# A change to a kernel

A Trainium2 kernel in raw Bass. Each change is traced through the code before it is run; then its result is given, and at the end why.

## The inputs

From the reference program:

~~~python
kernel_name = 'mk_gnn_ffn_d2_gnn_r32_921f54'
~~~

The reference program's inputs, by name, type and shape:

~~~text
x: float32 [3125, 256]
src: int32 [50000]
dst: int32 [50000]
edge_type_8: int32 [50000]
node_type_4: int32 [3125]
L0_gnn_W_qkv: float32 [256, 768]
L0_gnn_b_qkv: float32 [768]
L0_gnn_W_out: float32 [256, 256]
L0_gnn_b_out: float32 [256]
L0_ffn_gamma: float32 [256]
L0_ffn_beta: float32 [256]
L0_ffn_Wr: float32 [256, 8]
L0_ffn_br: float32 [8]
L0_ffn_W1: float32 [8, 256, 512]
L0_ffn_b1: float32 [8, 512]
L0_ffn_W2: float32 [8, 512, 256]
L0_ffn_b2: float32 [8, 256]
L1_gnn_k_linears: float32 [4, 256, 256]
L1_gnn_q_linears: float32 [4, 256, 256]
L1_gnn_v_linears: float32 [4, 256, 256]
L1_gnn_a_linears: float32 [4, 256, 256]
L1_gnn_relation_att: float32 [8, 4, 64, 64]
L1_gnn_relation_msg: float32 [8, 4, 64, 64]
L1_gnn_relation_pri: float32 [8, 4]
L1_gnn_skip: float32 [4]
L1_ffn_W_gat: float32 [256, 16]
L1_ffn_att_src: float32 [4, 4]
L1_ffn_att_dst: float32 [4, 4]
L1_ffn_b_gat: float32 [16]
L1_ffn_ln_gamma: float32 [16]
L1_ffn_ln_beta: float32 [16]
L1_ffn_W1: float32 [4, 256, 512]
L1_ffn_b1: float32 [4, 512]
L1_ffn_W2: float32 [4, 512, 256]
L1_ffn_b2: float32 [4, 256]
L1_ffn_edge_index: int32 [2, 32768]
~~~

## The kernel

This version passes the check below. Parts that the changes do not touch are left out, as marked.

~~~python
from contextlib import ExitStack, contextmanager
import numpy as np
import concourse.bass as bass
from concourse import mybir
P = 128
N, D = 3125, 256
NT = 25
NP = NT * P
GROUP = 5
E0 = 50000
ET = 392
ETP = 400
# ... lines 13 to 15 left out
SP_ = 512
U = 16
Q = 4
S = U // Q
# ... lines 20 to 25 stand in the diff
ALU = mybir.AluOpType
ACT = mybir.ActivationFunctionType
AX = mybir.AxisListType.X
F32, I32, BF = mybir.dt.float32, mybir.dt.int32, mybir.dt.bfloat16
class Chain:
    def __init__(self, eng, sem, start=0, base=None):
        self.eng, self.sem, self.n, self.base = eng, sem, start, base
    def mark(self, ins):
        ins.then_inc(self.sem, 1)
        self.n += 1
    def sync(self):
        self.eng.wait_ge(self.sem, self.n if self.base is None else self.base + self.n)
    def __call__(self, ins):
        self.mark(ins)
        self.sync()
# ... lines 41 to 45 left out
    def sem(self, name):
        self.nsem += 1
        self.sems.append(self.nc.alloc_semaphore(name=f"{name}_{self.nsem}"))
        return self.sems[-1]
    @contextmanager
    def block(self):
        with self.nc.Block() as block:
            yield block
        self.nc.clear_and_free_semaphores(self.sems)
        self.nc.all_engine_barrier()
        self.sems = []
    def sb(self, ctx, name, shape, dt=F32):
        self.nsem += 1
        return ctx.enter_context(self.nc.sbuf_tensor(f"{name}_{self.nsem}", shape, dt))
# ... lines 60 to 64 left out
def bc(ap, shape):
    return ap.to_broadcast(list(shape))
# ... lines 67 to 75 left out
    k.mask_pos = k.sb(ctx, "mask_pos", [P, GT], I32)
    k.glo = k.sb(ctx, "glo", [P, GT])
    k.ghi = k.sb(ctx, "ghi", [P, GT])
    k.mean = k.sb(ctx, "mean", [P, NT])
    k.rstd = k.sb(ctx, "rstd", [P, NT])
    k.stats = k.sb(ctx, "stats", [P, NT, 6])
    k.tmp1 = k.sb(ctx, "tmp1", [P, NT])
    k.tmp2 = k.sb(ctx, "tmp2", [P, NT])
    k.eps = k.sb(ctx, "eps", [P, 1])
# ... lines 85 to 87 left out
    k.v_d = k.dram("v_d", [NP, D])
# ... lines 89 to 94 left out
    k.mask_d = k.dram("mask_d", [NP * NP, 1], BF)
# ... lines 96 to 107 left out
def structure(k):
    nc, io = k.nc, k.io
    with ExitStack() as c:
        rows = k.sb(c, "rows", [100, 3, 4, P], I32)
# ... lines 112 to 126 left out
        nt_i = k.sb(c, "nt_i", [P, NP], I32)
        gd_f = k.sb(c, "gd_f", [P, GT])
        gs_f = k.sb(c, "gs_f", [P, GT])
        lo_i = k.sb(c, "lo_i", [P, GT], I32)
        pc = k.ps(c, "pc")
# ... lines 132 to 137 stand in the diff
            def _(sp):
                for j, name in enumerate(("src_rows", "rel_rows", "dst_rows")):
                    sp.dma_start(rows[:, j, :, :], io[name].rearrange("(p c) e -> p c e", c=4)).then_inc(s_load, 16)
                sp.dma_start(dst0[:, :], io["dst_t"]).then_inc(s_load, 16)
                sp.dma_start(nt_i[:, :], row_bc(io["ntype"], P)).then_inc(s_load, 16)
                sp.dma_start(gsrc[:, :], io["gsrc_t"]).then_inc(s_gload, 16)
                sp.dma_start(gdst[:, :], io["gdst_t"]).then_inc(s_gload, 16)
                sp.dma_start(k.x[:, :, :], io["x"].rearrange("(t p) d -> p t d", p=P)).then_inc(s_gload, 16)
# ... lines 146 to 174 left out
            def _(e):
# ... lines 176 to 184 left out
                e.sem_inc(s_rec, 1)
# ... lines 186 to 190 left out
                e.sem_inc(s_cnt, 1)
# ... lines 192 to 205 left out
                done(e.tensor_tensor(brow[:, :], sidx[0:1, 0:SP_], blk[0:1, 0:SP_], ALU.subtract))
                done(e.tensor_copy(k.step_etile[:, LAG:], brow[:, :]))
                done(e.tensor_tensor(sidx[:, SP_:], sidx[:, SP_:], blk[:, SP_:], ALU.subtract))
# ... lines 209 to 214 stand in the diff
                                                got[:, j, 2 * P:3 * P], ALU.mult, ALU.add))
                e.sem_inc(s_loc, 1)
                for j in range(4):
                    e.wait_ge(s_tr, 2 + j)
                    cols = slice(P * j, P * j + P)
                    done(e.tensor_copy(k.step_src[:, cols], pt[j][:, 0:P]))
# ... lines 221 to 227 stand in the diff
                done(e.tensor_copy(k.glo[:, :], lo_i[:, :]))
                done(e.tensor_copy(gd_f[:, :], gdst[:, 0:GT]))
                done(e.tensor_tensor(k.ghi[:, :], gd_f[:, :], k.glo[:, :], ALU.subtract))
                done(e.tensor_scalar(k.ghi[:, :], k.ghi[:, :], 1.0 / P, None, ALU.mult))
                done(e.tensor_copy(gs_f[:, :], gsrc[:, 0:GT]))
                done(e.scalar_tensor_tensor(k.mask_pos[:, :], gd_f[:, :], float(NP), gs_f[:, :], ALU.mult, ALU.add))
            @block.tensor
            def _(pe):
                pe.wait_ge(s_cnt, 1)
                pe.matmul(pc[:, 0:NT - 1], ones[:, :], low[:, :], start=True, stop=True).then_inc(s_tr, 1)
                pe.wait_ge(s_const, 2)
                pe.wait_ge(s_got, 64)
                for j in range(4):
# ... lines 241 to 258 stand in the diff
            done(e.tensor_scalar(k.mean[:, :], k.mean[:, :], 0.5, None, ALU.mult))
            done(e.tensor_tensor(k.tmp1[:, :], me, mo, ALU.subtract))
# ... lines 261 to 275 stand in the diff
    return 0 if j == 0 else 1
def project0(k, qres):
    nc, io = k.nc, k.io
    with ExitStack() as c:
        w = k.sb(c, "wqkv", [P, 2, 3 * D])
        b = k.sb(c, "bqkv", [P, 3 * D])
        xn = k.sb(c, "xn", [P, GROUP, D])
# ... lines 283 to 291 left out
        with k.block() as block:
            @block.sync
            def _(sp):
                sp.dma_start(w[:, :, :], io["W_qkv"].rearrange("(c p) n -> p c n", p=P)).then_inc(s_w, 16)
                sp.dma_start(b[:, :], row_bc(io["b_qkv"], P)).then_inc(s_w, 16)
                with sp.Fori(0, NT // GROUP) as i:
                    for j in range(GROUP):
                        sp.wait_ge(s_out, i * GROUP + j + 1)
                        for n in range(2):
                            sp.dma_start(dst[n][:, bass.ds(i * GROUP + j, 1), :].rearrange("p a b -> p (a b)"),
                                         stage[:, j, n * D:(n + 1) * D]).then_inc(s_sto[j], 16)
                for j in range(GROUP):
                    sp.wait_ge(s_sto[j], 32 * (NT // GROUP))
            @block.vector
            def _(e):
                e.wait_ge(s_w, 32)
                def norm(i, j, first):
# ... lines 309 to 311 left out
                    e.tensor_scalar(xn[:, j, :], tile_of(k.x, t), k.mean[:, bass.ds(t, 1)],
                                    k.rstd[:, bass.ds(t, 1)], ALU.subtract, ALU.mult).then_inc(s_xn, 1)
                def emit(i, j, first):
# ... lines 315 to 318 left out
                    e.tensor_tensor(tile_of(qres, t), pb[j % 2][:, 0:256], b[:, 0:256], ALU.add).then_inc(s_va, 1)
# ... lines 320 to 331 left out
            def _(a):
                def turn(i, first):
                    for j in range(GROUP):
                        t = i * GROUP + j
                        a.wait_ge(s_tr, t + 1)
                        if not first:
                            a.wait_ge(s_mm, t - GROUP + 1)
                        a.activation(xt[:, j, :, :], pt[j % 2][:, 0:256].rearrange("p (c n) -> p c n", c=2),
                                     ACT.Copy).then_inc(s_xt, 1)
                turn(0, True)
                with a.Fori(1, NT // GROUP) as i:
                    turn(i, False)
# ... lines 344 to 375 left out
def edge_scores(k, score, qres, idx_all, k_d, k_rows, heads):
    nc = k.nc
    TURNS = STEPS // U
    with ExitStack() as c:
# ... lines 380 to 384 left out
        idx = k.sb(c, "idx", [P, S, Q], I32)
# ... lines 386 to 392 left out
            def _(g):
                with g.Fori(0, TURNS) as i:
                    for b in range(S):
                        g.wait_ge(s_idx, i * S + b + 1)
                        g.sem_inc(s_let, 1)
                        for r in range(Q):
                            g.indirect_dma_start(kv[:, b, r, :], None, k_d,
                                                 bass.IndirectOffsetOnAxis(idx[:, b, r:r + 1], 0),
                                                 bounds_check=k_rows - 1, oob_is_err=True).then_inc(s_g[b], 16)
            @block.sync
            def _(sp):
                def fetch(n, b):
                    sp.dma_start(loc[:, b, :], row_bc(k.loc_d.rearrange("s e -> (s e)")[bass.ds(n * (Q * P), Q * P)], P)
                                 ).then_inc(s_l[b], 16)
                for b in range(2):
                    fetch(b, b)
                with sp.Fori(1, STEPS // (2 * Q)) as i:
                    for b in range(2):
                        sp.wait_ge(s_hot, i * 2 + b - 1)
                        fetch(i * 2 + b, b)
            @block.tensor
            def _(pe):
                load = registers(k, pe, k.step_block, NT - 1, "node")
                with pe.Fori(0, TURNS) as i:
                    node = load(i * U + LAG)
                    for j in range(S):
                        n, b = i * S + j, j % 2
                        pe.wait_ge(s_hot, n + 1)
                        pe.wait_ge(s_prod, n + 1)
                        for r in range(Q):
                            ins = pe.matmul(pq[b][:, r * D:(r + 1) * D], hot[:, b, r * P:(r + 1) * P],
                                            tile_of(qres, node[j * Q + r]), start=True, stop=True)
                        ins.then_inc(s_q, 1)
# ... lines 426 to 480 left out
def softmax_numerators(k, score, ex, scale, vv, idx, v_d, v_idx, v_rows):
    nc, io = k.nc, k.io
    L = CG * P
    with ExitStack() as c:
# ... lines 485 to 499 left out
        s_key, s_t, s_st, s_v, s_ends, s_e8, s_m8, s_full = [k.sem(x) for x in
# ... lines 501 to 505 left out
        with k.block() as block:
# ... lines 507 to 543 left out
            def _(g):
                g.wait_ge(s_idx, 1)
                for b in range(S):
                    for r in range(Q):
                        g.indirect_dma_start(vv[:, b, r, :], None, v_d,
                                             bass.IndirectOffsetOnAxis(idx[:, b, r:r + 1], 0),
                                             bounds_check=v_rows - 1, oob_is_err=True).then_inc(s_vv, 16)
# ... lines 551 to 571 left out
            def _(e):
                done = Chain(e, s_v)
                e.tensor_copy(idx[:, :, :], v_idx[:, 0:U].rearrange("p (b r) -> p b r", b=S)).then_inc(s_idx, 1)
# ... lines 575 to 581 left out
                e.sem_inc(s_sc, 1)
# ... lines 583 to 594 left out
                e.sem_inc(s_ends, 1)
                done(e.tensor_scalar(far[:, :], keyf, keyf[:, 0:1], -BIG, ALU.not_equal, ALU.mult))
                done(e.tensor_scalar(key[:, :], keyf, keyf[:, L - 1:L], -BIG, ALU.not_equal, ALU.mult))
# ... lines 598 to 600 left out
                done(e.memset(n8[:, :], -BIG))
                done(e.tensor_tensor(n8[:, 1:2 * CH], k8[:, 1:], k8[:, 0:2 * CH - 1], ALU.not_equal))
                done(e.tensor_scalar(n8[:, 1:2 * CH], n8[:, 1:2 * CH], -BIG, None, ALU.mult))
                segment_max((m8[:, :], k8[:, :]), n8, m8, 2 * CH)
                e.sem_inc(s_m8, 1)
                e.wait_ge(s_full, 32)
                done(e.scalar_tensor_tensor(top[:, :], far[:, :], full[:, 0:1], top[:, :], ALU.add, ALU.max))
# ... lines 608 to 614 stand in the diff
    with ExitStack() as c:
        msg = k.sb(c, "msg", [P, 2, Q, W])
        gap = k.sb(c, "gap", [P, 2, Q, P])
        pick = k.sb(c, "pick", [P, 2, Q, P])
        pm = [k.ps(c, f"pm{i}") for i in range(2 * Q)]
# ... lines 620 to 626 stand in the diff
                    for b in range(S):
                        g.wait_ge(s_idx, i * S + b + 1)
                        g.sem_inc(s_let, 1)
                        for r in range(Q):
                            g.indirect_dma_start(vv[:, b, r, :], None, v_d,
                                                 bass.IndirectOffsetOnAxis(idx[:, b, r:r + 1], 0),
                                                 bounds_check=v_rows - 1, oob_is_err=True).then_inc(s_g[b], 16)
            @block.scalar
            def _(a):
                with a.Fori(0, TURNS) as i:
                    for j in range(S):
                        n, b = i * S + j, j % 2
                        a.wait_ge(s_pick, n + 1)
                        for r in range(Q):
                            ins = a.activation(gap[:, b, r, :], k.iota[:, :], ACT.Abs,
                                               bias=k.step_neg[:, bass.ds(n * Q + r, 1)])
                        ins.then_inc(s_gap, 1)
                        a.wait_ge(s_gap, n + 1)
                        a.wait_ge(s_mm, n + 1)
                        a.activation(pick[:, b, :, :], gap[:, b, :, :], ACT.Relu, scale=-1.0, bias=k.one[:, 0:1]
# ... lines 647 to 652 stand in the diff
                e.sem_inc(s_acc, 1)
                e.sem_inc(s_pick, 2)
                def make(n, j, i, first):
                    b = j % 2
                    e.wait_ge(s_mm, n + 1)
                    w = ex[:, bass.ds(n * Q, Q), :]
# ... lines 659 to 661 left out
                    e.tensor_tensor(msg[:, b, :, 0:D].rearrange("p r (h d) -> p r h d", h=heads),
# ... lines 663 to 665 left out
                def next_indices(n, j):
                    e.wait_ge(s_msg, n + 1)
                    e.tensor_copy(idx[:, j, :], v_idx[:, bass.ds(n * Q + S * Q, Q)]).then_inc(s_idx, 1)
# ... lines 669 to 706 left out
def reciprocal_sums(k, e, s_v, acc, rden):
    done = Chain(e, s_v)
    done(e.tensor_scalar(rden[:, :, :], acc[:, :, D:], 1e-30, None, ALU.max))
    done(e.reciprocal(rden[:, :, :], rden[:, :, :]))
def finish0(k, acc):
    nc, io = k.nc, k.io
    with ExitStack() as c:
# ... lines 714 to 716 left out
        hn = k.sb(c, "hn", [P, GROUP, D])
        xn = k.sb(c, "xn", [P, GROUP, D])
# ... lines 719 to 741 stand in the diff
                    if not first:
                        e.wait_ge(s_tr, t - GROUP + 1)
                        e.wait_ge(s_x, t - GROUP + 1)
                    e.tensor_scalar(xn[:, j, :], tile_of(k.x, t), k.mean[:, bass.ds(t, 1)],
                                    k.rstd[:, bass.ds(t, 1)], ALU.subtract, ALU.mult).then_inc(s_a, 1)
                    e.tensor_tensor(hn[:, j, :].rearrange("p (d h) -> p h d", h=H),
                                    tile_of(acc, t)[:, 0:D].rearrange("p (h d) -> p h d", h=H),
                                    bc(tile_of(rden, t).unsqueeze(2), (P, H, D // H)), ALU.mult).then_inc(s_b, 1)
                    e.wait_ge(s_a, t + 1)
                    e.wait_ge(s_b, t + 1)
                    e.tensor_tensor(hn[:, j, :], hn[:, j, :], xn[:, j, :], ALU.add).then_inc(s_hn, 1)
                def turn(i, first, last):
                    for j in range(GROUP):
# ... lines 755 to 758 left out
                        e.wait_ge(s_hn, t + 1)
# ... lines 760 to 772 stand in the diff
                    for j in range(GROUP):
                        t = i * GROUP + j
                        a.wait_ge(s_tr, t + 1)
                        if not first:
                            a.wait_ge(s_mm, t - GROUP + 1)
                        a.activation(xt[:, j, :, :], pt[j % 2][:, 0:256].rearrange("p (c n) -> p c n", c=2),
                                     ACT.Copy).then_inc(s_xt, 1)
                turn(0, True)
                with a.Fori(1, NT // GROUP) as i:
                    turn(i, False)
            @block.tensor
            def _(pe):
# ... lines 785 to 805 left out
                turn(0, True, False)
# ... lines 807 to 825 stand in the diff
        gb = k.sb(c, "gb", [P, 2, 2])
        xn = k.sb(c, "xn", [P, GROUP, D])
# ... lines 828 to 832 left out
        n_w = 1 + 2 * bool(affine)
        with k.block() as block:
            @block.sync
            def _(sp):
                sp.dma_start(wr[:, :, :], io[w_router].rearrange("(c p) n -> p c n", p=P)).then_inc(s_w, 16)
                if affine:
                    for n, name in enumerate(affine):
                        sp.dma_start(gb[:, n, :], io[name].rearrange("p c -> p c")).then_inc(s_w, 16)
            @block.vector
            def _(e):
# ... lines 843 to 849 stand in the diff
                    e.tensor_copy(xnt[:, :, bass.ds(t * P, P)], xt[:, j, :, :]).then_inc(s_xk, 1)
                def turn(i, first, last):
                    for j in range(GROUP):
# ... lines 853 to 858 left out
                        e.tensor_copy(tile_of(router, t), pr[j % 2][:, 0:R]).then_inc(s_r, 1)
# ... lines 860 to 917 left out
def top2_gates(k, score, gate, E, b_router=None):
    nc, io = k.nc, k.io
    with ExitStack() as c:
# ... lines 921 to 927 left out
        s_b, s_v, s_d, s_e = [k.sem(x) for x in ("b_loaded", "dve", "gap_ready", "exp_ready")]
        wide = lambda a: bc(a[:, :].unsqueeze(2), (P, NT, E))
        iota = bc(k.iota[:, 0:E].unsqueeze(1), (P, NT, E))
        with k.block() as block:
            if b_router:
                @block.sync
                def _(sp):
                    sp.dma_start(b[:, :], row_bc(io[b_router], P)).then_inc(s_b, 16)
            @block.vector
            def _(e):
# ... lines 938 to 951 left out
                done(e.tensor_tensor(m[1][:, :], m[1][:, :], m[0][:, :], ALU.subtract))
                e.sem_inc(s_d, 1)
                e.wait_ge(s_e, 1)
                done(e.tensor_scalar(ww[0][:, :], ww[1][:, :], 1.0, None, ALU.add))
                done(e.reciprocal(ww[0][:, :], ww[0][:, :]))
# ... lines 957 to 960 left out
            @block.scalar
# ... lines 962 to 968 stand in the diff
    @block.gpsimd
    def _(g):
        g.memset(zero1[:, :], 0.0).then_inc(s_z, 1)
        g.wait_ge(s_z, 1)
        def scatter(b):
            g.sem_inc(s_let, 1)
# ... lines 975 to 992 stand in the diff
    FC = F // P
    W1, b1, W2, b2 = "W1_0", "b1_0", "W2_0", "b2_0"
    with ExitStack() as c:
        w1 = k.sb(c, "w1", [P, E, 2, F])
        w2 = k.sb(c, "w2", [P, E, FC, D])
        b1s = k.sb(c, "b1s", [P, E, FC])
        b2s = k.sb(c, "b2s", [P, E, D])
        ht = k.sb(c, "ht", [P, 2, FC, P])
        y = k.sb(c, "y", [P, 2, D])
        ph = [k.ps(c, f"ph{i}") for i in range(2)]
# ... lines 1003 to 1010 stand in the diff
                sp.dma_start(w2[:, :, :, :], io[W2].rearrange("e (c p) d -> p e c d", p=P)).then_inc(s_w, 16)
                sp.dma_start(b1s[:, :, :], io[b1]).then_inc(s_w, 16)
                sp.dma_start(b2s[:, :, :].rearrange("p e d -> p (e d)"),
                             row_bc(io[b2].rearrange("e d -> (e d)"), P)).then_inc(s_w, 16)
            @block.tensor
            def _(pe):
                pe.wait_ge(s_w, 64)
                def hidden(i, n, first):
                    if not first:
                        pe.wait_ge(s_g, i * E + n - 1)
# ... lines 1021 to 1025 left out
                def output(i, n, first):
                    pe.wait_ge(s_g, i * E + n + 1)
                    if not first:
                        pe.wait_ge(s_b, i * E + n - 1)
# ... lines 1030 to 1043 left out
            def _(a):
                a.wait_ge(s_w, 64)
                def turn(i, first):
                    for n in range(E):
                        a.wait_ge(s_h, i * E + n + 1)
                        if not (first and n < 2):
                            a.wait_ge(s_y, i * E + n - 1)
                        for f in range(FC):
                            ins = a.activation(ht[:, n % 2, f, :], ph[n % 2][:, f * P:(f + 1) * P], ACT.Gelu,
                                               bias=b1s[:, n, f:f + 1])
# ... lines 1054 to 1058 left out
            def _(e):
                e.wait_ge(s_w, 64)
                e.sem_inc(s_x, 1)
                with e.Fori(0, NT) as i:
                    for n in range(E):
                        e.wait_ge(s_y, i * E + n + 1)
                        e.tensor_tensor(y[:, n % 2, :], py[n % 2][:, 0:D], b2s[:, n, :], ALU.add).then_inc(s_b, 1)
                        e.wait_ge(s_b, i * E + n + 1)
                        e.wait_ge(s_x, i * E + n + 1)
# ... lines 1068 to 1074 stand in the diff
    with ExitStack() as c:
        w = k.sb(c, "wkvq", [P, 3, T, 2, D])
        rel = k.sb(c, "rel", [P, 2, 2, R, 64])
        pri = k.sb(c, "pri", [P, R, 4])
        xn = k.sb(c, "xn", [P, GROUP, D])
        xm = k.sb(c, "xm", [P, GROUP, T, 2, P])
        kvt = k.sb(c, "kvt", [P, 2, 4, P])
        stage = k.sb(c, "stage", [P, 2, 2, R, D])
# ... lines 1083 to 1086 left out
        s_w, s_blk, s_v, s_xn, s_tr, s_xm, s_kv, s_q, s_kvt, s_qs = [k.sem(x) for x in
# ... lines 1088 to 1092 left out
        with k.block() as block:
# ... lines 1094 to 1126 left out
            def _(e):
# ... lines 1128 to 1135 left out
                e.sem_inc(s_rel, 1)
                def norm(t, j, first):
                    if not first:
                        e.wait_ge(s_tr, t - GROUP + 1)
                    e.tensor_scalar(xn[:, j, :], tile_of(k.x, t), k.mean[:, bass.ds(t, 1)],
                                    k.rstd[:, bass.ds(t, 1)], ALU.subtract, ALU.mult).then_inc(s_xn, 1)
# ... lines 1142 to 1167 left out
            def _(a):
                def turn(i, first):
                    for j in range(GROUP):
# ... lines 1171 to 1176 left out
                        a.activation(tile_of(qres, t), pq[:, 0:D], ACT.Copy).then_inc(s_qs, 1)
# ... lines 1178 to 1232 left out
def finish1(k, acc):
    nc, io = k.nc, k.io
    T = 4
    with ExitStack() as c:
# ... lines 1237 to 1240 left out
        xm = k.sb(c, "xm", [P, GROUP, T, 2, P])
        pt = [k.ps(c, f"pt{i}") for i in range(2)]
# ... lines 1243 to 1248 stand in the diff
                sp.dma_start(w[:, :, :, :], io["a_linears"].rearrange("t (c p) o -> p t c o", p=P)).then_inc(s_w, 16)
                sp.dma_start(skip[:, :], row_bc(io["skip"], P)).then_inc(s_w, 16)
            @block.scalar
            def _(a):
                a.wait_ge(s_w, 32)
                a.activation(skip[:, :], skip[:, :], ACT.Sigmoid).then_inc(s_sig, 1)
            @block.vector
            def _(e):
                done = Chain(e, s_v)
                reciprocal_sums(k, e, k.sem("sums"), acc, rden)
# ... lines 1259 to 1262 left out
                e.sem_inc(s_wr, 1)
# ... lines 1264 to 1270 left out
                def masks(t, j, first):
# ... lines 1272 to 1274 left out
                    for n in range(T):
                        e.scalar_tensor_tensor(
                            xm[:, j, n, :, :], bc(k.ntype[:, bass.ds(t * P, P)].unsqueeze(1), (P, 2, P)), float(n),
                            pt[j % 2][:, 0:2 * P].rearrange("p (c n) -> p c n", c=2), ALU.is_equal,
                            ALU.mult).then_inc(s_xm, 1)
                def turn(i, first, last):
                    for j in range(GROUP):
# ... lines 1282 to 1284 left out
                        if not last or j + 3 < GROUP:
# ... lines 1286 to 1291 stand in the diff
                turn(0, True, False)
# ... lines 1293 to 1299 stand in the diff
                def turned(t, j, first):
# ... lines 1301 to 1307 left out
                def turn(i, first, last):
                    for j in range(GROUP):
# ... lines 1310 to 1313 left out
                        if not first or j >= 2:
                            pe.wait_ge(s_x, t - held(j))
# ... lines 1316 to 1327 left out
def gate_tables(k, h16, gs, gd, rs_all, xnt):
    nc, io = k.nc, k.io
    E, F = 4, 512
    FC = F // P
    B = 8
    with ExitStack() as c:
# ... lines 1334 to 1346 left out
        idx = k.sb(c, "idx", [P, 2, B], I32)
# ... lines 1348 to 1350 left out
        py = [k.ps(c, f"py{i}") for i in range(2)]
        s_w, s_v, s_t, s_tk, s_row, s_all, s_mx, s_cp = [k.sem(x) for x in
# ... lines 1353 to 1361 left out
        rows = k.mask_d.rearrange("(t p f) o -> p t (f o)", p=P, f=NP)
# ... lines 1363 to 1368 left out
        with k.block() as block:
            @block.sync
            def _(sp):
# ... lines 1372 to 1375 left out
                for j in range(2):
                    sp.dma_start(mask[:, j, :], rows[:, j, :]).then_inc(s_m[j], 16)
# ... lines 1378 to 1396 left out
            def _(g):
                g.sem_inc(s_rk, 2)
                g.wait_ge(s_gs, 16)
                g.sem_inc(s_fetch, 1)
                def fetch(n, b, i):
                    g.wait_ge(s_rk, n + 1)
                    g.tensor_copy(idx[:, b, :], k.gpair[:, bass.ds(n * B, B), 1]).then_inc(s_idx, 1)
                    g.wait_ge(s_idx, n + 1)
                    g.sem_inc(s_fetch, 1)
                    for j in range(B):
                        g.indirect_dma_start(rs[:, b, j, :], None, k.gs_d,
                                             bass.IndirectOffsetOnAxis(idx[:, b, j:j + 1], 0),
                                             bounds_check=NP - 1, oob_is_err=True).then_inc(s_rows[b], 16)
                def keep(n, b, turns):
                    g.wait_ge(s_rows[b], turns * (16 * B))
                    g.tensor_copy(rs_all[:, bass.ds(n * B, B), :], rs[:, b, :, :]).then_inc(s_rk, 1)
# ... lines 1413 to 1465 left out
            def _(a):
# ... lines 1467 to 1476 left out
                def gelu(m, b, n):
                    a.wait_ge(s_h, m + 1)
                    a.wait_ge(s_y, m + 1)
                    for f in range(FC):
                        ins = a.activation(ht[:, b, f, :], ph[b][:, f * P:(f + 1) * P], ACT.Gelu,
                                           bias=b1s[:, n, f:f + 1])
# ... lines 1483 to 1537 left out
def gate_sums(k, gs, gd, rs_all, yall, score):
    nc, io = k.nc, k.io
    B = 8
    C = NT * 20
    with ExitStack() as c:
        idx = k.sb(c, "idx", [P, 2, B], I32)
# ... lines 1544 to 1547 left out
        lo = k.sb(c, "lo", [P, 2, B, P])
        hi = k.sb(c, "hi", [P, 2, B, NT])
# ... lines 1550 to 1559 left out
        s_w, s_first, s_idx, s_v, s_e, s_ex, s_hot, s_mm, s_own, s_ownx, s_var, s_std = [k.sem(x) for x in
# ... lines 1561 to 1565 left out
        with k.block() as block:
            @block.sync
            def _(sp):
                for n, name in enumerate(("b_gat", "ln_gamma", "ln_beta")):
                    sp.dma_start(par[:, n, :], row_bc(io[name], P)).then_inc(s_w, 16)
                sp.dma_start(b2s[:, :, :].rearrange("p e d -> p (e d)"),
                             row_bc(io["b2_1"].rearrange("e d -> (e d)"), P)).then_inc(s_w, 16)
                y_from = k.y_d.rearrange("(t p) e d -> p t e d", p=P)
                for j in range(NT // GROUP):
                    ts = slice(j * GROUP, (j + 1) * GROUP)
                    sp.dma_start(yall[:, ts, :, :], y_from[:, ts, :, :]).then_inc(s_yin[j], 16)
# ... lines 1577 to 1594 left out
            def _(a):
                a.wait_ge(s_own, 1)
                a.activation(own[:, :, 0:4], own[:, :, 0:4], ACT.Exp).then_inc(s_ownx, 1)
                with a.Fori(0, GT // (2 * B)) as i:
                    for b in range(2):
                        a.wait_ge(s_e, i * 2 + b + 1)
                        a.activation(f[:, b, :, 0:4], ev[:, b, :, :], ACT.Exp).then_inc(s_ex, 1)
                a.wait_ge(s_var, 1)
                a.activation(v1[:, :], v1[:, :], ACT.Sqrt, bias=k.eps[:, 0:1]).then_inc(s_std, 1)
            @block.tensor
            def _(pe):
                pe.wait_ge(s_first, 1)
                pe.matmul(pa[:, 0:C], zero[:, 0:P], zero[:, :], start=True, stop=False, skip_group_check=True)
                with pe.Fori(0, GT // (2 * B)) as i:
                    for b in range(2):
                        for j in range(B):
                            pe.wait_ge(s_hot, (i * 2 + b) * B + j + 1)
                            pe.matmul(pa[:, 0:C], lo[:, b, j, :], wide[:, j % 4, :], start=False, stop=False,
                                      skip_group_check=True).then_inc(s_mm, 1)
                pe.matmul(pa[:, 0:C], zero[:, 0:P], zero[:, :], start=False, stop=True,
                          skip_group_check=True).then_inc(s_mm, 1)
            @block.vector
            def _(e):
# ... lines 1618 to 1683 left out
                e.wait_ge(s_mm, GT + 2 * B + 1)
# ... lines 1685 to 1697 left out
                e.sem_inc(s_var, 1)
                e.wait_ge(s_std, 1)
# ... lines 1700 to 1705 left out
def combine(k, yall, gate, to):
    E = 4
    s_x, s_o = [k.sem(f"x_ready{g}") for g in range(NT // GROUP)], k.sem("stored")
    s_scaled = k.sem("scaled")
    with k.block() as block:
        @block.vector
        def _(e):
            for t in range(0, 3 * GROUP, GROUP):
                for n in range(E):
                    for j in range(GROUP):
                        if n:
                            e.wait_ge(s_x[t // GROUP], (n - 1) * GROUP + j + 1)
                        e.scalar_tensor_tensor(k.x[:, t + j, :], yall[:, t + j, n, :], gate[:, t + j, n:n + 1],
                                               k.x[:, t + j, :], ALU.mult, ALU.add).then_inc(s_x[t // GROUP], 1)
        @block.scalar
        def _(a):
            for t in range(3 * GROUP, NT, GROUP):
                for n in range(E):
                    for j in range(t, t + GROUP):
                        ins = a.activation(yall[:, j, n, :], yall[:, j, n, :], ACT.Copy, scale=gate[:, j, n:n + 1])
                    ins.then_inc(s_scaled, 1)
        @block.gpsimd
        def _(g):
            for t in range(3 * GROUP, NT, GROUP):
                for n in range(E):
                    g.wait_ge(s_scaled, (t // GROUP - 3) * E + n + 1)
                    if n:
                        g.wait_ge(s_x[t // GROUP], n * GROUP)
                    to = k.x[:, t:t + GROUP, :]
                    g.tensor_tensor(to, to, yall[:, t:t + GROUP, n, :], ALU.add).then_inc(s_x[t // GROUP], GROUP)
        @block.sync
        def _(sp):
            full = to[0:(NT - 1) * P, :].rearrange("(t p) d -> p t d", p=P)
            for t in (GROUP * g for g in (0, 3, 1, 2, 4)):
                sp.wait_ge(s_x[t // GROUP], GROUP * E)
                n = min(t + GROUP, NT - 1)
                sp.dma_start(full[:, t:n, :], k.x[:, t:n, :]).then_inc(s_o, 16)
            sp.dma_start(to[(NT - 1) * P:, :], k.x[0:to.shape[0] - (NT - 1) * P, NT - 1, :]).then_inc(s_o, 16)
            sp.wait_ge(s_o, 16 * (NT // GROUP + 1))
# ... lines 1745 to 1749 left out
        def _(sp):
            sp.dma_start(to[0:(NT - 1) * P, :].rearrange("(t p) d -> p t d", p=P), k.x[:, 0:NT - 1, :]).then_inc(s_o, 16)
            sp.dma_start(to[(NT - 1) * P:, :], k.x[0:to.shape[0] - (NT - 1) * P, NT - 1, :]).then_inc(s_o, 16)
            sp.wait_ge(s_o, 32)
# ... lines 1754 to 1775 left out
        mix1(k, dumps[3] if dumps else out)
def attention(k, layer):
# ... lines 1778 to 1784 stand in the diff
        (project0, project1)[layer](k, qres)
        ex = k.sb(c, "ex", [P, SP_, H])
        vv = k.sb(c, "vv", [P, S, Q, D])
        idx = k.sb(c, "idx", [P, S, Q], I32)
        with ExitStack() as c2:
# ... lines 1790 to 1809 stand in the diff
    with ExitStack() as c:
        gate = k.sb(c, "gate", [P, NT, 4])
        score = k.sb(c, "score", [P, NT, 4])
# ... lines 1813 to 1823 stand in the diff
        top2_gates(k, score, gate, 4)
# ... lines 1825 to 1879 left out
~~~

## The check

Each version is built for the chip and then run in the instruction-level simulator with its race detector on. The run must end, and the outputs must be finite and agree with the reference within bounds. A version can fail by a data race, a semaphore race, a deadlock, NaN or inf, wrong values, a read of memory that it has not written, or a refusal by the build. The simulator fills memory that was never written with NaN and refuses most reads of bytes that still belong to an earlier tile.

## Change 1, to the kernel above

~~~diff
--- before.py
+++ after.py
@@ -20,6 +20,7 @@
 LAG = 8
 GE = 32768
 GT = GE // P
+EARLY_MARKS = 16
 H = 8
 BIG = 1.0e30
 LN_EPS = 1e-5
@@ -132,6 +133,7 @@
         pt = [k.ps(c, f"pt{i}") for i in range(4)]
         s_load, s_gload, s_const, s_v, s_cnt, s_rec, s_recd = [k.sem(x) for x in
             ("loaded", "gate_loaded", "const_done", "dve", "counts_summed", "rec_ready", "rec_stored")]
+        s_bn = k.sem("statistics")
         s_step, s_got, s_tr, s_loc, s_locd = [k.sem(x) for x in ("steps_ready", "got", "turned", "loc_ready", "loc_stored")]
         with k.block() as block:
             @block.sync
@@ -209,6 +211,11 @@
                 done(e.tensor_scalar(sidx[:, SP_:], sidx[:, SP_:], float(ETP - 1), None, ALU.min))
                 done(e.tensor_copy(k.step_tile[:, :], sidx[:, SP_:]))
                 e.sem_inc(s_step, 1)
+                e.wait_ge(s_gload, 16 * 3)
+                with e.Fori(0, NT // GROUP) as i:
+                    for j in range(GROUP):
+                        row_stats(k, e, i * GROUP + j, s_bn)
+                e.wait_ge(s_bn, NT)
                 e.wait_ge(s_got, 64)
                 for j in range(4):
                     done(e.scalar_tensor_tensor(locr[:, j, :], bc(blk[:, SP_ + j:SP_ + j + 1], (P, P)), -float(P),
@@ -221,7 +228,6 @@
                     done(e.tensor_copy(k.step_rel[:, cols], pt[j][:, P:2 * P]))
                     done(e.scalar_tensor_tensor(k.step_neg[:, cols], blk[:, cols], float(P), pt[j][:, 2 * P:3 * P],
                                                 ALU.mult, ALU.subtract))
-                e.wait_ge(s_gload, 16 * 3)
                 done(e.tensor_copy(k.gpair[:, :, 0], gdst[:, :]))
                 done(e.tensor_copy(k.gpair[:, :, 1], gsrc[:, :]))
                 done(e.tensor_scalar(lo_i[:, :], gdst[:, 0:GT], P - 1, None, ALU.bitwise_and))
@@ -241,18 +247,15 @@
                     for r in range(3):
                         ins = pe.transpose(pt[j][:, r * P:(r + 1) * P], got[:, j, r * P:(r + 1) * P], k.ident[:, :])
                     ins.then_inc(s_tr, 1)
-def ln_stats(k, x):
+def row_stats(k, e, t, done):
+    e.bn_stats(k.stats[:, bass.ds(t, 1), :].rearrange("p a b -> p (a b)"), tile_of(k.x, t)).then_inc(done, 1)
+def ln_scales(k, twice=False):
     nc = k.nc
     s_v, s_var, s_std = k.sem("ln_dve"), k.sem("ln_var"), k.sem("ln_std")
     with k.block() as block:
         @block.vector
         def _(e):
-            with e.Fori(0, NT // GROUP) as i:
-                for j in range(GROUP):
-                    e.bn_stats(k.stats[:, bass.ds(i * GROUP + j, 1), :].rearrange("p a b -> p (a b)"),
-                               x[:, bass.ds(i * GROUP + j, 1), :].rearrange("p a b -> p (a b)")).then_inc(s_v, 1)
-            done = Chain(e, s_v, start=NT)
-            done.sync()
+            done = Chain(e, s_v)
             me, mo = k.stats[:, :, 1], k.stats[:, :, 4]
             ve, vo = k.stats[:, :, 2], k.stats[:, :, 5]
             done(e.tensor_tensor(k.mean[:, :], me, mo, ALU.add))
@@ -261,15 +264,22 @@
             done(e.tensor_tensor(k.tmp1[:, :], k.tmp1[:, :], k.tmp1[:, :], ALU.mult))
             done(e.tensor_tensor(k.tmp2[:, :], ve, vo, ALU.add))
             done(e.tensor_scalar(k.tmp2[:, :], k.tmp2[:, :], 1.0 / D, None, ALU.mult))
-            e.scalar_tensor_tensor(k.tmp1[:, :], k.tmp1[:, :], 0.25, k.tmp2[:, :], ALU.mult,
-                                   ALU.add).then_inc(s_var, 1)
+            done(e.scalar_tensor_tensor(k.tmp1[:, :], k.tmp1[:, :], 0.25, k.tmp2[:, :], ALU.mult, ALU.add))
+            e.sem_inc(s_var, 1)
             e.wait_ge(s_std, 1)
-            e.reciprocal(k.rstd[:, :], k.tmp2[:, :]).then_inc(s_var, 1)
-            e.wait_ge(s_var, 2)
+            done(e.reciprocal(k.rstd[:, :], k.tmp2[:, :]))
+            if twice:
+                done(e.tensor_tensor(k.tmp1[:, :], k.tmp1[:, :], k.rstd[:, :], ALU.mult))
+                done(e.tensor_tensor(k.tmp1[:, :], k.tmp1[:, :], k.rstd[:, :], ALU.mult))
+                e.sem_inc(s_var, 1)
+                e.wait_ge(s_std, 2)
+                done(e.reciprocal(k.tmp2[:, :], k.tmp2[:, :]))
+                done(e.tensor_tensor(k.rstd[:, :], k.rstd[:, :], k.tmp2[:, :], ALU.mult))
         @block.scalar
         def _(a):
-            a.wait_ge(s_var, 1)
-            a.activation(k.tmp2[:, :], k.tmp1[:, :], ACT.Sqrt, bias=k.eps[:, 0:1]).then_inc(s_std, 1)
+            for n in range(1 + twice):
+                a.wait_ge(s_var, n + 1)
+                a.activation(k.tmp2[:, :], k.tmp1[:, :], ACT.Sqrt, bias=k.eps[:, 0:1]).then_inc(s_std, 1)
 def tile_of(t3, t, n=1):
     return t3[:, bass.ds(t, n), :].rearrange("p a b -> p (a b)")
 def held(j):
@@ -608,7 +618,7 @@
                 done(e.scalar_tensor_tensor(top[:, :], key[:, :], full[:, 1:2], top[:, :], ALU.add, ALU.max))
                 e.tensor_tensor(top[:, :], st2, top[:, :], ALU.subtract).then_inc(s_dif, 1)
                 e.wait_ge(s_bk, 8)
-def edge_messages(k, ex, acc, vv, idx, v_d, v_idx, v_rows, heads):
+def edge_messages(k, ex, acc, vv, idx, v_d, v_idx, v_rows, heads, clear):
     nc = k.nc
     W = D + H
     TURNS = STEPS // U
@@ -620,7 +630,19 @@
         s_gap, s_first, s_idx, s_msg, s_exc, s_pick, s_mm, s_acc, s_let = [k.sem(x) for x in
             ("gap_ready", "msg_first", "idx_ready", "msg_ready", "ex_ready", "pick_ready", "summed", "added", "fetch_let")]
         s_g = [k.sem(f"rows_in{b}") for b in range(S)]
+        neg = k.sb(c, "neg", [P, NP // 4], BF)
+        s_neg, s_cleared = k.sem("neg_ready"), k.sem("mask_cleared")
         with k.block() as block:
+            if clear:
+                @block.sync
+                def _(sp):
+                    sp.wait_ge(s_neg, 1)
+                    fill = k.mask_d.rearrange("(t p n f) o -> t p n (f o)", p=P, n=4, f=NP // 4)
+                    for t in range(NT):
+                        if t >= 2:
+                            sp.wait_ge(s_cleared, 16 * (t - 1))
+                        sp.dma_start(fill[t], bc(neg[:, :].unsqueeze(1), (P, 4, NP // 4))).then_inc(s_cleared, 16)
+                    sp.wait_ge(s_cleared, 16 * NT)
             @block.gpsimd
             def _(g):
                 with g.Fori(0, TURNS - 1) as i:
@@ -647,6 +669,7 @@
                                      ).then_inc(s_pick, 1)
             @block.vector
             def _(e):
+                e.memset(neg[:, :], -BIG).then_inc(s_neg, 1)
                 e.memset(acc[:, :, :], 0.0).then_inc(s_first, 1)
                 e.wait_ge(s_first, 1)
                 e.sem_inc(s_mm, 2)
@@ -719,23 +742,17 @@
         xt = k.sb(c, "xt", [P, GROUP, 2, P])
         pt = [k.ps(c, f"pt{i}") for i in range(2)]
         py = [k.ps(c, f"py{i}") for i in range(2)]
-        neg = k.sb(c, "neg", [P, NP // 4], BF)
-        s_neg, s_cleared = k.sem("neg_ready"), k.sem("mask_cleared")
         s_w, s_v, s_a, s_b, s_hn, s_tr, s_xt, s_mm, s_y, s_x = [k.sem(x) for x in
             ("w_loaded", "dve", "normed", "scaled", "h_ready", "turned", "xt_ready", "product", "biased", "x_ready")]
+        s_bn = k.sem("statistics")
         with k.block() as block:
+            mark_mask(k, block, c, 0, EARLY_MARKS)
             @block.sync
             def _(sp):
                 sp.dma_start(w[:, :, :], io["W_out"].rearrange("(c p) n -> p c n", p=P)).then_inc(s_w, 16)
                 sp.dma_start(b[:, :], row_bc(io["b_out"], P)).then_inc(s_w, 16)
-                sp.wait_ge(s_neg, 1)
-                clear = k.mask_d.rearrange("(t p n f) o -> t p n (f o)", p=P, n=4, f=NP // 4)
-                for t in range(NT):
-                    sp.dma_start(clear[t], bc(neg[:, :].unsqueeze(1), (P, 4, NP // 4))).then_inc(s_cleared, 16)
-                sp.wait_ge(s_cleared, 16 * NT)
             @block.vector
             def _(e):
-                e.memset(neg[:, :], -BIG).then_inc(s_neg, 1)
                 e.wait_ge(s_w, 32)
                 reciprocal_sums(k, e, s_v, acc, rden)
                 def scaled(t, j, first):
@@ -760,13 +777,15 @@
                         e.tensor_tensor(xn[:, j, :], py[j % 2][:, 0:D], b[:, :], ALU.add).then_inc(s_y, 1)
                         e.wait_ge(s_y, t + 1)
                         e.tensor_tensor(tile_of(k.x, t), tile_of(k.x, t), xn[:, j, :], ALU.add).then_inc(s_x, 1)
+                        e.wait_ge(s_x, t + 1)
+                        row_stats(k, e, t, s_bn)
                 for j in range(3):
                     scaled(j, j, True)
                 turn(0, True, False)
                 with e.Fori(1, NT // GROUP - 1) as i:
                     turn(i, False, False)
                 turn(NT // GROUP - 1, False, True)
-                e.wait_ge(s_x, NT)
+                e.wait_ge(s_bn, NT)
             @block.scalar
             def _(a):
                 def turn(i, first):
@@ -807,19 +826,7 @@
                 with pe.Fori(1, NT // GROUP - 1) as i:
                     turn(i, False, False)
                 turn(NT // GROUP - 1, False, True)
-def normalize(k, x, out):
-    nc = k.nc
-    s_v = k.sem("normed")
-    with k.block() as block:
-        @block.vector
-        def _(e):
-            with e.Fori(0, NT // GROUP) as i:
-                for j in range(GROUP):
-                    t = i * GROUP + j
-                    e.tensor_scalar(tile_of(out, t), tile_of(x, t), k.mean[:, bass.ds(t, 1)],
-                                    k.rstd[:, bass.ds(t, 1)], ALU.subtract, ALU.mult).then_inc(s_v, 1)
-            e.wait_ge(s_v, NT)
-def columns(k, x, xnt, router, w_router, R, affine):
+def columns(k, xnt, router, w_router, R, affine):
     nc, io = k.nc, k.io
     with ExitStack() as c:
         wr = k.sb(c, "wr", [P, 2, R])
@@ -843,7 +850,7 @@
                 def norm(t, j, first):
                     if not first:
                         e.wait_ge(s_tr, t - GROUP + 1)
-                    e.tensor_scalar(xn[:, j, :], tile_of(x, t), k.mean[:, bass.ds(t, 1)],
+                    e.tensor_scalar(xn[:, j, :], tile_of(k.x, t), k.mean[:, bass.ds(t, 1)],
                                     k.rstd[:, bass.ds(t, 1)], ALU.subtract, ALU.mult).then_inc(s_xn, 1)
                 def keep(t, j):
                     e.wait_ge(s_xt, t + 1)
@@ -962,7 +969,7 @@
             def _(a):
                 a.wait_ge(s_d, 1)
                 a.activation(ww[1][:, :], m[1][:, :], ACT.Exp).then_inc(s_e, 1)
-def mark_mask(k, block, c):
+def mark_mask(k, block, c, lo, hi):
     idx = k.sb(c, "idx", [P, 2], I32)
     zero1 = k.sb(c, "zero1", [P, 1], BF)
     s_i, s_mark, s_let, s_z = [k.sem(x) for x in ("pos_ready", "marked", "scatter_let", "zero_ready")]
@@ -975,18 +982,18 @@
             g.indirect_dma_start(k.mask_d, bass.IndirectOffsetOnAxis(idx[:, b:b + 1], 0), zero1[:, :], None,
                                  bounds_check=NP * NP - 1, oob_is_err=True).then_inc(s_mark, 16)
         for b in range(2):
-            g.tensor_copy(idx[:, b:b + 1], k.mask_pos[:, b:b + 1]).then_inc(s_i, 1)
+            g.tensor_copy(idx[:, b:b + 1], k.mask_pos[:, lo + b:lo + b + 1]).then_inc(s_i, 1)
         g.wait_ge(s_i, 2)
         scatter(0)
-        with g.Fori(0, GT // 2 - 1) as i:
+        with g.Fori(0, (hi - lo) // 2 - 1) as i:
             for b in range(2):
                 g.wait_ge(s_mark, i * 32 + 16 * b + 16)
                 scatter(1 - b)
-                g.tensor_copy(idx[:, b:b + 1], k.mask_pos[:, bass.ds(i * 2 + b + 2, 1)]).then_inc(s_i, 1)
+                g.tensor_copy(idx[:, b:b + 1], k.mask_pos[:, bass.ds(i * 2 + (lo + b + 2), 1)]).then_inc(s_i, 1)
                 g.wait_ge(s_i, i * 2 + b + 3)
-        g.wait_ge(s_mark, 16 * (GT - 1))
+        g.wait_ge(s_mark, 16 * (hi - lo - 1))
         scatter(1)
-        g.wait_ge(s_mark, 16 * GT)
+        g.wait_ge(s_mark, 16 * (hi - lo))
 def experts(k, xnt, gate, E):
     nc, io = k.nc, k.io
     F = 512
@@ -1003,8 +1010,9 @@
         py = [k.ps(c, f"py{i}") for i in range(2)]
         s_w, s_h, s_g, s_y, s_b, s_x = [k.sem(x) for x in
             ("w_loaded", "hidden", "gelu_ready", "product", "biased", "x_ready")]
+        s_bn = k.sem("statistics")
         with k.block() as block:
-            mark_mask(k, block, c)
+            mark_mask(k, block, c, EARLY_MARKS, GT)
             @block.sync
             def _(sp):
                 sp.dma_start(w1[:, :, :, :], io[W1].rearrange("e (c p) f -> p e c f", p=P)).then_inc(s_w, 16)
@@ -1068,7 +1076,9 @@
                         e.scalar_tensor_tensor(tile_of(k.x, i), y[:, n % 2, :],
                                                tile_of(gate, i)[:, n:n + 1], tile_of(k.x, i),
                                                ALU.mult, ALU.add).then_inc(s_x, 1)
-                e.wait_ge(s_x, NT * E + 1)
+                    e.wait_ge(s_x, i * E + (E + 1))
+                    row_stats(k, e, i, s_bn)
+                e.wait_ge(s_bn, NT)
 def project1(k, qres):
     nc, io = k.nc, k.io
     T, R = 4, 8
@@ -1243,6 +1253,7 @@
         py = [k.ps(c, f"py{i}") for i in range(2)]
         s_w, s_v, s_sig, s_wr, s_hn, s_tr, s_xm, s_mm, s_x = [k.sem(x) for x in
             ("w_loaded", "dve", "sigmoid", "w_ready", "h_ready", "turned", "masked", "product", "x_ready")]
+        s_bn = k.sem("statistics")
         with k.block() as block:
             @block.sync
             def _(sp):
@@ -1286,6 +1297,8 @@
                             scaled(t + 3, (j + 3) % GROUP, first and j + 3 < GROUP)
                         e.wait_ge(s_mm, t + 1)
                         e.tensor_tensor(tile_of(k.x, t), tile_of(k.x, t), py[j % 2][:, 0:D], ALU.add).then_inc(s_x, 1)
+                        e.wait_ge(s_x, t + 1)
+                        row_stats(k, e, t, s_bn)
                 for j in range(3):
                     scaled(j, j, True)
                 masks(0, 0, True)
@@ -1293,7 +1306,7 @@
                 with e.Fori(1, NT // GROUP - 1) as i:
                     turn(i, False, False)
                 turn(NT // GROUP - 1, False, True)
-                e.wait_ge(s_x, NT)
+                e.wait_ge(s_bn, NT)
             @block.tensor
             def _(pe):
                 pe.wait_ge(s_wr, 1)
@@ -1778,7 +1791,7 @@
     heads, rows, scale = ((8, NP, 32 ** -0.5), (4, NP * 8, 1.0))[layer]
     k_d, v_d = ((k.k_d, k.v_d), (k.kr_d, k.vr_d))[layer]
     steps = (k.step_src, k.step_rel)[layer]
-    ln_stats(k, k.x)
+    ln_scales(k)
     with ExitStack() as c:
         acc = k.sb(c, "acc", [P, NT, D + H])
         qres = acc[:, :, 0:D]
@@ -1790,20 +1803,16 @@
             score = k.sb(c2, "score", [P, ETP, H])
             edge_scores(k, score, qres, steps, k_d, rows, heads)
             softmax_numerators(k, score, ex, scale, vv, idx, v_d, steps, rows)
-        edge_messages(k, ex, acc, vv, idx, v_d, steps, rows, heads)
+        edge_messages(k, ex, acc, vv, idx, v_d, steps, rows, heads, clear=layer == 0)
         (finish0, finish1)[layer](k, acc)
 def mix0(k):
     with ExitStack() as c:
         gate = k.sb(c, "gate", [P, NT, 8])
-        ln_stats(k, k.x)
+        ln_scales(k, twice=True)
         xnt = k.sb(c, "xnt", [P, 2, NP])
         with ExitStack() as c2:
             router = k.sb(c2, "router", [P, NT, 8])
-            with ExitStack() as c3:
-                xn = k.sb(c3, "xn", [P, NT, D])
-                normalize(k, k.x, xn)
-                ln_stats(k, xn)
-                columns(k, xn, xnt, router, "Wr", 8, ("gamma", "beta"))
+            columns(k, xnt, router, "Wr", 8, ("gamma", "beta"))
             top2_gates(k, router, gate, 8, "br")
         experts(k, xnt, gate, 8)
 def mix1(k, out):
@@ -1813,11 +1822,11 @@
         gs = k.sb(c, "gs", [P, NT, 20])
         gd = k.sb(c, "gd", [P, NT, 8])
         rs_all = k.sb(c, "rs_all", [P, GT, 20])
-        ln_stats(k, k.x)
+        ln_scales(k)
         with ExitStack() as c2:
             xnt = k.sb(c2, "xnt", [P, 2, NP])
             router = k.sb(c2, "router", [P, NT, 16])
-            columns(k, k.x, xnt, router, "W_gat", 16, None)
+            columns(k, xnt, router, "W_gat", 16, None)
             gate_tables(k, router, gs, gd, rs_all, xnt)
         yall = k.sb(c, "yall", [P, NT, 4, D])
         gate_sums(k, gs, gd, rs_all, yall, score)
~~~

### Trace

1. Hunks in order.
   - `EARLY_MARKS = 16`; `structure` gains `s_bn`, 25 `row_stats` into `k.stats`, and an earlier `s_gload` wait.
   - `ln_stats` splits into `row_stats` and `ln_scales(twice)`, which use `mean`, `rstd`, `tmp1`, `tmp2`, `s_v`, `s_var`, `s_std`.
   - `edge_messages` gains `neg` [P, 800] BF, `s_neg`, `s_cleared` and a sync program that fills `k.mask_d` for layer 0.
   - `finish0` loses that fill and gains marks 0 to 15 and `row_stats`.
   - `normalize` is removed; `columns` reads `k.x`.
   - `mark_mask` takes `lo, hi`; `experts` marks 16 to 255 and adds `row_stats`; `finish1` adds `row_stats`.
   - `attention`, `mix0` and `mix1` change their calls.

2. `structure`. Does the earlier wait have its increments? Exactly three loads increment `s_gload`: `gsrc`, `gdst` and `k.x`. The sum is 48 and the wait is `16 * 3`, so it passes only when all three have landed. The printed sync lines issue them without a wait ahead of them. The loop is 5 trips of 5, t = 0..24, each `bn_stats` writing six floats of its own slice of `k.stats`. `e.wait_ge(s_bn, NT)` is met by 25 Vector increments. The later `gpair` copies of `gdst` and `gsrc` still follow the moved wait on the same engine. This closes at the `s_bn` wait.

3. `ln_scales`, single use. `k.stats` was written in an earlier block whose Vector program waited on `s_bn`, and `block()` ends in `all_engine_barrier`. Every Vector operation goes through `done`, which increments `s_v` and waits for it. `e.sem_inc(s_var, 1)` follows a completed `tmp1`. Scalar waits for 1, writes `tmp2` and raises `s_std`; Vector waits for 1 and forms `rstd`. It closes.

4. `ln_scales(twice=True)`. Is the algebra that of the two normalisations? The first pass gives (x - mean) * r1 with r1 = 1/sqrt(v + eps), whose mean is 0 and variance v * r1 * r1. The two multiplications leave that in `tmp1`. Scalar's second turn gives sqrt(tmp1 + eps) in `tmp2`, and `rstd` becomes r1 * r2. `columns` then applies (x - mean) * r1 * r2. The old mean of `xn` was zero up to rounding. Can the second `tmp2` write overtake its first reader? The reciprocal of `tmp2` was waited on before `sem_inc(s_var, 1)` took the count to 2. It does not overtake.

5. `edge_messages`, fill source. `neg` is written by `e.memset(neg[:, :], -BIG)` with `s_neg`, and sync waits for 1 before it reads. `neg` lives until after the final `sp.wait_ge(s_cleared, 16 * NT)`. It grows SBUF by 1600 bytes per partition, which is small, while `finish0` loses the same.

6. The fill loop by hand. All 25 DMAs increment one semaphore, `s_cleared`, by 16 each.
   - t = 0: no wait, DMA 0 issued.
   - t = 1: no wait, DMA 1 issued. Up to 32 increments are now outstanding.
   - t = 2: `sp.wait_ge(s_cleared, 16 * (t - 1))` waits for 16, with DMAs 0 and 1 both in flight.
   Whose increments meet 16? Possibly all of DMA 0's, or some of each. The Trainium skill's DMA page says that completion is not FIFO per issuing engine, that each SDMA engine posts its own +1, and that two in-flight DMAs sharing one semaphore can satisfy a wait meant for the first with early increments of the second.

7. Is there another order that makes the wait exact? `sp` waits on nothing else between issues. At t = 12 the wait is 176, DMAs 0 to 11 have been issued, and 192 is reachable; at least one increment may be missing from either of the last two. At t = 24 the wait is 368 of a reachable 384. So every wait from t = 2 to t = 24 can be met by different increments. Only the last, 400 of 400, is exact.

8. Does it harm data? The destinations `fill[t]` are disjoint and `neg` is only read, so the intermediate waits merely throttle, and the last wait holds the whole fill. Values would be right. The fault is in the semaphore itself, which the check's race detector covers. Elsewhere the printed code keeps partial DMA waits on separate semaphores (`s_sto[j]`, `s_g[b]`, `s_l[b]`, `s_m[j]`), or keeps only one DMA outstanding, as in `mark_mask`. The removed fill waited only for the total. The new waits break that pattern.

9. `finish0`. `mark_mask(…, 0, 16)`: one scatter before the loop, 7 trips of 2 inside, one after, which makes 16. The index column read last is 6*2 + 0 + 1 + 2 = 15. Each wait, 16 then 32 up to 240, comes with every issued scatter counted, so one is outstanding at a time. The mask fill ended in the previous block behind the barrier, so marks cannot be overwritten by it. `row_stats` follows `e.wait_ge(s_x, t + 1)`, so it sees the new `k.x` tile.

10. `experts`. 240 marks: 1 + 119*2 + 1 = 240; the last column is 118*2 + 16 + 1 + 2 = 255, inside `GT` = 256. `s_x` starts at 1 and reaches i*8 + 9 after eight adds of tile i, which is the new wait; at i = 24 it is 201. `s_bn` reaches 25.

11. `finish1` and `columns`. `row_stats` waits for `s_x` at t + 1, and the tensor engine's waits on `s_x` are unchanged. `columns` takes `k.x` where `x` was passed; the printed use is replaced and the left-out lines cannot be read. `ln_scales` in `mix1` uses the stats of `finish1`, the last printed writer of `k.x` before it.

12. Weighing. The arithmetic, indices and lifetimes close. The fault met first is in layer 0's `edge_messages`: `sp.wait_ge(s_cleared, 16 * (t - 1))` with two DMAs able to be in flight on `s_cleared`. It is present in the program on every schedule, from t = 2. The forecast is a semaphore race on `s_cleared`; the remaining doubt is whether the detector treats DMAs of one issuing queue as ordered.

Verdict before the run: it fails with a semaphore race (chance of passing: 17 in 100).

### Result

The version failed with a semaphore race.

~~~text
SemaphoreRace: SP (I-2174) waits for semaphore $114 mask_cleared_179 >= 16, which can be met by SP (I-2171) (incremented it to 16) and also by SP (I-2172) (incremented it to 32): on hardware the wait may pass after either.
~~~

## Trying a fix

Steps 6 and 7 found this fault. SP (I-2174) is the t = 2 wait for 16 on `mask_cleared_179`; SP (I-2171) and SP (I-2172) are the fills t = 0 and t = 1, which bring it to 16 and 32. A semaphore per parity makes each wait exact and keeps two fills in flight.

~~~diff
--- before.py
+++ after.py
@@ -632,5 +632,5 @@
         s_g = [k.sem(f"rows_in{b}") for b in range(S)]
         neg = k.sb(c, "neg", [P, NP // 4], BF)
-        s_neg, s_cleared = k.sem("neg_ready"), k.sem("mask_cleared")
+        s_neg, s_cleared = k.sem("neg_ready"), [k.sem(f"mask_cleared{b}") for b in range(2)]
         with k.block() as block:
             if clear:
@@ -641,7 +641,8 @@
                     for t in range(NT):
                         if t >= 2:
-                            sp.wait_ge(s_cleared, 16 * (t - 1))
-                        sp.dma_start(fill[t], bc(neg[:, :].unsqueeze(1), (P, 4, NP // 4))).then_inc(s_cleared, 16)
-                    sp.wait_ge(s_cleared, 16 * NT)
+                            sp.wait_ge(s_cleared[t % 2], 16 * (t // 2))
+                        sp.dma_start(fill[t], bc(neg[:, :].unsqueeze(1), (P, 4, NP // 4))).then_inc(s_cleared[t % 2], 16)
+                    for b in range(2):
+                        sp.wait_ge(s_cleared[b], 16 * ((NT + 1 - b) // 2))
             @block.gpsimd
             def _(g):
~~~

Fill t waits for fill t - 2 on its own semaphore, and that semaphore's next increment is issued only afterwards, so no other fill can meet the wait. The last waits are 16 * 13 and 16 * 12, together all 25 fills. One more semaphore is taken and no SBUF. The remaining risk is a fault hidden behind the first: the second normalisation's rounding, the unwaited `neg` memset in layer 1, or left-out lines. Chance of passing: 86 in 100.

The patched version passed the check.

The run confirms that a semaphore per parity makes each wait exact; the patched version was not run on a chip. The patch cures the fault and adds no more order than needed: fill t waits for fill t - 2, so two fills may still be in flight. It gives up one semaphore and no part of the change. The printed code shows no other place to mend. The hunks outside the fill passed together, and no run tested one alone.

## Why change 1 failed

A wait on a semaphore that DMAs share is exact where every increment that it does not count is ordered after the wait or after the increments that it counts. With one engine that both issues and waits, as SP here, this holds where the value is the sum of all increments issued so far. At t = 2 the wait asks for 16 while fills 0 and 1 have both been issued on `s_cleared`, and the increments of fill 1 are ordered after neither. The Trainium skill's DMA page gives the ground: completion is not FIFO per issuing engine. Before the change, `finish0` issued all 25 fills and waited once, for `16 * NT`.

On a chip the early wait would only loosen the throttle: the destinations are disjoint, `neg` is only read, and the last wait covers all 25. The code therefore shows no harm to data.

The trace in hindsight. The forecast was right. Step 6 decided it, with the wait for 16 while 32 can arrive; step 8 holds that the values stay correct, which the code supports, though the failing version ended before its outputs were compared.

Step 7 is too narrow in "at least one increment may be missing from either of the last two". At t = 12, 192 less 176 leaves up to 16 increments that may be missing. The earlier waits are inexact too, so one lagging SDMA engine may still owe increments of fills before 10.

The result settles step 12's doubt: the detector does not treat the increments of these two DMAs of SP as ordered. The patched version supports the closures of steps 2 to 5 and 9 to 11 under the check. Step 11 rested partly on left-out lines of `columns`.

To carry over. When a change throttles a stream of DMAs with waits on one shared semaphore, check at each wait that its value equals the sum of all increments issued so far, or that every increment it leaves out is ordered after the wait or after those that it counts. Where neither holds, the wait can be met by the wrong DMA. To keep two in flight, give each its own semaphore.
